# A change to a kernel

A Trainium2 kernel in raw Bass. Each change is traced through the code before it is run; then its result is given, and at the end why.

## The inputs

The reference program's inputs, by name, type and shape:

~~~text
L0_attn_a_x: float32 [4, 512, 128]
L0_attn_a_W: float32 [400, 128]
L0_attn_b_Wi: float32 [128, 128]
L0_attn_b_Wf: float32 [128, 128]
L0_attn_b_Wg: float32 [128, 128]
L0_attn_b_conv_i: float32 [128, 4]
L0_attn_b_conv_f: float32 [128, 4]
L0_attn_b_g_norm_weight: float32 [128]
L0_attn_b_Wo: float32 [128, 128]
L0_ffn_gate_w: float32 [8, 128]
L0_ffn_expert_bias: float32 [8]
L0_ffn_w1: float32 [8, 128, 352]
L0_ffn_w2: float32 [8, 352, 128]
L0_ffn_w3: float32 [8, 128, 352]
~~~

## The kernel

This version passes the check below. Parts that the changes do not touch are left out, as marked.

~~~python
from contextlib import ExitStack
import concourse.bass as bass
from concourse import mybir
F32 = mybir.dt.float32
BF16 = mybir.dt.bfloat16
I32 = mybir.dt.int32
U32 = mybir.dt.uint32
ALU = mybir.AluOpType
ACT = mybir.ActivationFunctionType
AX = mybir.AxisListType
ADD, SUB, MUL = ALU.add, ALU.subtract, ALU.mult
P = 128
B, T, C = 4, 512, 128
NT = B * T // P
TB = T // P
H, HS = 16, 8
VW = HS + 1
GH = 4
NG = H // GH
GROUPS = B * NG
NE, HID = 8, 352
HC = [(0, 128), (128, 128), (256, 96)]
HP = P * len(HC)
TOPK = 2
HT = NT // 2
JOBS = 24
LN_EPS = 1e-5
LOG_EPS = 1e-7
CONV_K = 4
NEG = -1e30
OFF = [(i, j) for i in range(1, TB) for j in range(i)]
PAIR = {ij: n for n, ij in enumerate(OFF + [(j, j) for j in range(TB)])}
NOFF = len(OFF)
UNITS = 10
def unit_plan():
    plan = []
    for r in range(0, GH, 2):
        plan += [("diag", r), ("far", r), ("diag", r + 1), ("far", r + 1), ("mid", r)]
    return plan
PLAN = unit_plan()
def block_at(r, i, j):
    if i == j:
        return PLAN.index(("diag", r)), P * j
    if j == 1:
        return PLAN.index(("mid", r - r % 2)), 256 * (r % 2) + P * (i - 2)
    u = PLAN.index(("far", r))
    return (u, P * (i - 1)) if j == 0 else (u, 384)
def build(nc, x, W, Wi, Wf, Wg, conv_i, conv_f, gnw, Wo, gate_w, ebias, w1, w2, w3, out):
    x_rows = x.rearrange("b (t p) c -> p (b t) c", p=P)
    out_rows = out.rearrange("b (t p) c -> p (b t) c", p=P)
    xr = [nc.dram_tensor(f"routed_rows{hf}", [JOBS * P, C], F32, kind="Internal").ap() for hf in range(2)]
    parts_d = nc.dram_tensor("parts", [2, 2, H, 5, HS, T], BF16, kind="Internal").ap()
    gates_d = nc.dram_tensor("gates", [2, 2, H, 3, T], BF16, kind="Internal").ap()
    yr = [nc.dram_tensor(f"routed_out{hf}", [JOBS * P, C], F32, kind="Internal").ap() for hf in range(2)]
    with ExitStack() as ctx:
        def sb(name, shape, dt=F32):
            return ctx.enter_context(nc.sbuf_tensor(name, shape, dt))
        def sem(name):
            return ctx.enter_context(nc.semaphore(name))
        ps = ctx.enter_context(nc.psum_tensor("ps", [P, 8, 512], F32))
# ... lines 61 to 74 left out
        WT = sb("WT", [P, 3 * C + H])
# ... lines 76 to 101 left out
        def link(ins, sems={"dve": s_dve, "act": s_act, "pool": s_pool}, engs={"dve": nc.vector, "act": nc.scalar, "pool": nc.gpsimd}, who="dve"):
            count[who] += 1
            ins.then_inc(sems[who], 1)
            engs[who].wait_ge(sems[who], count[who])
        def bc(ap, shape):
            return ap.to_broadcast(shape)
        def norm_stats(n, hf):
            v = nc.vector
            t = range(HT * hf, HT * hf + HT)
            for i in t:
                ins = v.bn_stats(st6[:, i, :], xt[:, i, :])
            link(ins)
            for i in t:
                ins = v.bn_aggr(mv[:, i, :], st6[:, i, :])
            ins.then_inc(s_var, 1)
        def norm_root(n, hf):
            g = nc.gpsimd
            t = slice(HT * hf, HT * hf + HT)
            g.wait_ge(s_var, 2 * n + hf + 1)
            link(g.tensor_scalar(lnv[:, t], mv[:, t, 1], LN_EPS, None, ADD), who="pool")
            g.tensor_tensor(lnr[:, t], lnv[:, t], mhalf[:, :], ALU.pow).then_inc(s_std, 1)
        def norm_apply(n, hf):
            v = nc.vector
            if n:
                v.wait_ge(s_xTp, 4 * n - 2 + 2 * hf)
            v.wait_ge(s_std, 2 * n + hf + 1)
            for i in range(HT * hf, HT * hf + HT):
                v.tensor_scalar(xh[:, i, :], xt[:, i, :], mv[:, i, 0:1], lnr[:, i:i + 1], SUB, MUL).then_inc(s_norm, 1)
        def turn_tensor(n, c, bank):
            pe = nc.tensor
            pe.wait_ge(s_norm, NT * n + 4 * c + 4)
            for k in range(4):
                i = 4 * c + k
                ins = pe.transpose(ps[:, bank, P * k:P * k + P], xh[:, i, :], ident[:, :])
            ins.then_inc(s_xTp, 1)
        def turn_scalar(n, c, bank):
            a = nc.scalar
            a.wait_ge(s_xTp, 4 * n + c + 1)
            a.activation(xT[:, 512 * c:512 * c + 512], ps[:, bank, :], ACT.Copy).then_inc(s_xT, 1)
        L8 = sb("L8", [P, HT, NE])
        V8 = sb("V8", [P, HT, NE])
        Q8 = sb("Q8", [P, HT, NE])
        oh = sb("oh", [P, TOPK, HT, NE])
        m1 = sb("m1", [P, HT])
        m2 = sb("m2", [P, HT])
        wts = sb("wts", [P, TOPK, HT])
        chosen = sb("chosen", [P, HT, NE], BF16)
        totE = sb("totE", [P, NE, HT])
# ... lines 150 to 152 left out
        ends = sb("ends", [P, NE])
        first = sb("first", [P, NE])
        cmp16 = sb("cmp16", [P, NE, HT])
        cmpj = sb("cmpj", [P, JOBS, NE])
        slotf = sb("slotf", [P, TOPK, HT])
        slots = sb("slots", [P, 2, TOPK, HT], U32)
        jobf = sb("jobf", [P, JOBS])
        job_expert = sb("job_expert", [P, 2, JOBS], I32)
        room = sb("room", [P, (2 * B + B) * T])
        qk = room[:, 0:2 * B * T].rearrange("p (n b t) -> p n b t", n=2, b=B)
        GT = room[0:H, 2 * B * T:3 * B * T].rearrange("p (b t) -> p b t", b=B)
# ... lines 164 to 168 left out
        def asb(name, shape, dt=F32):
            return att.enter_context(nc.sbuf_tensor(name, shape, dt))
# ... lines 171 to 173 left out
        PP = asb("PP", [P, 2, UNITS, 512])
# ... lines 175 to 190 left out
        QS = asb("QS", [102, 2, 8, T], BF16)
        KS = asb("KS", [102, 2, 8, T], BF16)
        A = asb("A", [P, 4, 512])
        E = asb("E", [P, 4, 512])
        OT = asb("OT", [P, 7, P])
        tmp = asb("tmp", [P, 3, GH, VW])
        YS = asb("YS", [P, TB, H, VW])
        rn = asb("rn", [P, TB, H])
# ... lines 199 to 235 left out
        BK_S, BK_D, BK_OFF, BK_DIA, BK_T = 0, 3, 5, 6, 7
        NCONST = 13
        PARTS, GPARTS = 9, 5
        STACKS = 16 * 8
        STORES = 16 * 10
        def proj_sync():
            sp = nc.sync
            for b in range(B):
                sp.dma_start(xt[:, TB * b:TB * b + TB, :], x_rows[:, TB * b:TB * b + TB, :]).then_inc(s_x, 16)
            sp.dma_start(Wrows[:, :, :], W[0:3 * C, :].rearrange("(n p) c -> p n c", p=P)).then_inc(s_w, 16)
            sp.dma_start(Wgr[:, :], W[3 * C:3 * C + H, :]).then_inc(s_w, 16)
            sp.dma_start(gwr[:, :], gate_w).then_inc(s_w, 16)
            sp.dma_start(ebt[:, :], ebias.partition_broadcast(P)).then_inc(s_eb, 16)
        def fill_sync():
            sp = nc.sync
            sp.wait_ge(s_const, 4)
            for t in (QS, KS):
                rows96 = t[72:96].rearrange("p s h t -> p (s h t)").bitcast(F32).rearrange("p (n c) -> p n c", c=C)
                sp.dma_start(rows96, bc(zeros[0:24, :].unsqueeze(1), [24, rows96.shape[1], C])).then_inc(s_fill, 16)
                gates = t[96:102].rearrange("p s h (n c) -> p (s h n) c", c=P)
                sp.dma_start(gates, bc(onesb[0:6, :].unsqueeze(1), [6, gates.shape[1], P])).then_inc(s_fill, 16)
        def clear_sync():
            sp = nc.sync
            sp.wait_ge(s_const, NCONST)
            for hf in range(2):
                sp.dma_start(xr[hf].rearrange("(p n) c -> p n c", p=P),
                             bc(zeros[:, :].unsqueeze(1), [P, JOBS, C])).then_inc(s_zero, 16)
        def stack_sync(n):
# ... lines 264 to 276 left out
            if n >= 2:
                sp.wait_ge(s_S, UNITS * 2 * (n - 1))
            heads = slice(8 * half, 8 * half + 8)
            for k in range(3):
# ... lines 281 to 290 left out
            def part1(t, v):
                link(g.memset(t[:], v), who="pool")
            def triangle(t, op, fill, base, pattern, cm):
                g.affine_select(out=t[:], in_=t[:], compare_op=op, fill=fill, base=base,
                                pattern=pattern, channel_multiplier=cm).then_inc(s_const, 1)
# ... lines 296 to 321 left out
        def bound_pool(hf):
            g = nc.gpsimd
            g.wait_ge(s_mx, 4 * (hf + 1))
            b2 = slice(2 * hf, 2 * hf + 2)
            g.partition_all_reduce(mxa[:, b2, :].rearrange("p b n -> p (b n)"), mx[:, b2, :].rearrange("p b n -> p (b n)"),
                                   P, bass.bass_isa.ReduceOp.max).then_inc(s_mxa, 1)
        def weights_tensor():
            pe = nc.tensor
            pe.wait_ge(s_const, 1)
            pe.wait_ge(s_w, 48)
            for n in range(3):
                pe.transpose(ps[:, 7, P * n:P * n + P], Wrows[:, n, :], ident[:, :])
            pe.transpose(ps[:, 7, 3 * P:3 * P + H], Wgr[:, :], ident[0:H, 0:H])
            pe.transpose(ps[:, 7, 3 * P + H:3 * P + H + NE], gwr[:, :], ident[0:NE, 0:NE]).then_inc(s_wT, 1)
# ... lines 336 to 392 left out
        def gates_scalar(hf):
            a = nc.scalar
            t = slice(HT * hf, HT * hf + HT)
            a.wait_ge(s_vz, 4 * (hf + 1))
            link(a.activation(az[:, t], z[:, t], ACT.Abs), who="act")
            link(a.activation(az[:, t], az[:, t], ACT.Exp, scale=-1.0), who="act")
            a.activation(az[:, t], az[:, t], ACT.Ln, bias=1.0).then_inc(s_l, 1)
        def decays_scalar(hf):
            a = nc.scalar
            b2 = slice(2 * hf, 2 * hf + 2)
            a.wait_ge(s_dif, hf + 1)
            a.activation(dec[:, b2], dec[:, b2], ACT.Exp).then_inc(s_exp, 1)
            a.activation(rowf[:, b2, 1:TB, :], rowf[:, b2, 1:TB, :], ACT.Exp).then_inc(s_exp, 1)
        def gates_vector(hf):
# ... lines 407 to 409 left out
            v.wait_ge(s_l, hf + 1)
            v.scalar_tensor_tensor(lg[:, t], z[:, t], 0.0, az[:, t], ALU.min, SUB).then_inc(s_lg, 1)
            v.wait_ge(s_gp, hf + 1)
            own, whole = (ps[:, 6, o:o + HT * H].rearrange("p (b t h) -> p b t h", b=2, t=TB) for o in (0, HT * H))
# ... lines 414 to 424 left out
        def gate_rows_vector(b):
            v = nc.vector
            v.wait_ge(s_gTp, b + 1)
            v.tensor_copy(GT[:, b, :], ps[0:H, 7, :]).then_inc(s_gT, 1)
        def bound_vector(hf):
            v = nc.vector
            for b in range(2 * hf, 2 * hf + 2):
                for n in range(2):
                    v.wait_ge(s_qk, 2 * b + n + 1)
                    v.tensor_reduce(mx[:, b, n:n + 1], qk[:, n, b, :], AX.X, ALU.max, apply_absolute_value=True).then_inc(s_mx, 1)
        def bound_scale_vector(hf):
            v = nc.vector
            b2 = slice(2 * hf, 2 * hf + 2)
            v.wait_ge(s_mxa, hf + 1)
            link(v.tensor_scalar(mxa[:, b2, :], mxa[:, b2, :], 1e-8, None, MUL))
            link(v.tensor_tensor(fs[:, b2], mxa[:, b2, 0], mxa[:, b2, 1], MUL))
            link(v.tensor_scalar(fs[:, b2], fs[:, b2], 1e-20, 1e30, ALU.max, ALU.min))
            link(v.reciprocal(fs[:, b2], fs[:, b2]))
            link(v.tensor_scalar(fs[:, b2], fs[:, b2], 1.25, 1.0, MUL, ALU.min))
            v.tensor_scalar(feps[:, b2], fs[:, b2], LOG_EPS, None, MUL).then_inc(s_fs, 1)
        def parts_vector(b, step):
# ... lines 446 to 462 left out
                for n in range(2):
                    v.tensor_copy(pt[:, n, 1, :], rest[:, n, :]).then_inc(s_part, 1)
            elif step == 4:
                v.wait_ge(s_part, done + 7)
                for n in range(2):
                    v.tensor_tensor(pt[:, n, 2, :], rest[:, n, :], pt[:, n, 1, :], SUB).then_inc(s_part, 1)
            elif step == 5:
                if b:
                    v.wait_ge(s_store, STORES * b)
                v.wait_ge(s_gT, b + 1)
                v.tensor_copy(gp[:, 0, 0, :], GT[:, b, :]).then_inc(s_gpart, 1)
            elif step == 6:
                v.wait_ge(s_gpart, gdone + 1)
                v.tensor_tensor(gr[:, :], GT[:, b, :], gp[:, 0, 0, :], SUB).then_inc(s_gpart, 1)
            elif step == 7:
                v.wait_ge(s_gpart, gdone + 2)
                v.tensor_copy(gp[:, 0, 1, :], gr[:, :]).then_inc(s_gpart, 1)
            elif step == 8:
                v.wait_ge(s_gpart, gdone + 3)
                v.tensor_tensor(gp[:, 0, 2, :], gr[:, :], gp[:, 0, 1, :], SUB).then_inc(s_gpart, 1)
            elif step == 9:
                v.wait_ge(s_gpart, gdone + 4)
                v.tensor_scalar(gp[:, 1, :, :], gp[:, 0, :, :], -1.0, None, MUL).then_inc(s_gpart, 1)
        def decayed_pool(b, n):
            g = nc.gpsimd
            if n == 0:
                g.wait_ge(s_exp, 2 * (b // 2) + 2)
                g.wait_ge(s_vz, 2 * b + 2)
                if b >= 2:
                    g.wait_ge(s_pv, UNITS * NG * (b - 1))
            j = (OFF + [(k, k) for k in range(TB)])[n][1]
            if n < NOFF:
                g.tensor_tensor(vp[:, b % 2, n, :, :], va[:, TB * b + j, :, :],
                                bc(dec[:, b, n, :].unsqueeze(2), [P, H, VW]), MUL).then_inc(s_vp, 1)
            else:
                g.tensor_copy(vp[:, b % 2, n, :, :], va[:, TB * b + j, :, :]).then_inc(s_vp, 1)
        LAG = 4
        LAST = UNITS * (GROUPS + 2) + LAG + 4
        def at(U, offset, stage, width=1):
            G, n = divmod(U - offset, UNITS)
            if 0 <= G < GROUPS and n < width:
                stage(G, n)
        def scores_tensor(G, u):
            pe = nc.tensor
            b, g = divmod(G, NG)
            n, half = 2 * b + g // 2, g % 2
            slot = n % 2
            kind, r = PLAN[u]
            U = UNITS * G + u
            if u == 0 and half == 0:
                pe.wait_ge(s_stack[slot], STACKS * (b + 1))
            if U >= 3:
                pe.wait_ge(s_A, U - 2)
            bank = ps[:, BK_S + U % 3, :]
            def block(col, width, r, j, t0):
                h = 4 * half + r
                return pe.matmul(bank[:, col:col + width], KS[0:96, slot, h, P * j:P * j + P],
                                 QS[0:96, slot, h, t0:t0 + width], start=True, stop=True)
            if kind == "diag":
                for j in range(TB):
                    ins = block(P * j, P, r, j, P * j)
            elif kind == "far":
                block(0, 384, r, 0, P)
                ins = block(384, P, r, 2, 3 * P)
            else:
                block(0, 256, r, 1, 2 * P)
                ins = block(256, 256, r + 1, 1, 2 * P)
            ins.then_inc(s_S, 1)
            if kind == "diag":
                hh = GH * G + r
                if hh >= 2:
                    pe.wait_ge(s_E, hh - 1)
                h = 4 * half + r
                dst = ps[:, BK_D + hh % 2, :]
                for j in range(TB):
                    pe.matmul(dst[:, P * j:P * j + P], KS[96:102, slot, h, P * j:P * j + P], QS[96:102, slot, h, P * j:P * j + P],
                              start=(j == 0), stop=False, skip_group_check=True)
                pe.matmul(dst, identb[:, :], negmask[:, :, :].rearrange("p j t -> p (j t)"), start=False, stop=True,
                          skip_group_check=True).then_inc(s_D, 1)
        def sums_tensor(G, n):
            pe = nc.tensor
            b, g = divmod(G, NG)
            i, j = (OFF + [(k, k) for k in range(TB)])[n]
            if n == 0:
                pe.wait_ge(s_vp, len(PAIR) * (b + 1))
                pe.wait_ge(s_Q, UNITS * (G + 1))
                if G:
                    pe.wait_ge(s_Oo, G)
            if n == NOFF:
                pe.wait_ge(s_PD, GH * (G + 1))
                if G:
                    pe.wait_ge(s_Od, G)
            bank = BK_OFF if i != j else BK_DIA
            for r in range(GH):
                u, col = block_at(r, i, j)
                ins = pe.matmul(ps[32 * r:32 * r + VW, bank, P * i:P * i + P], vp[:, b % 2, n, GH * g + r, :],
                                PP[:, G % 2, u, col:col + P], start=(n in (0, NOFF)), stop=False, skip_group_check=True)
            ins.then_inc(s_pv, 1)
        def turn_sums_tensor(G, part2):
            pe = nc.tensor
            if part2:
                pe.wait_ge(s_Y, 2 * G + 1)
                pe.wait_ge(s_Od, G + 1)
            else:
                pe.wait_ge(s_Oo, G + 1)
                if G:
                    pe.wait_ge(s_Y, 2 * G)
            for k in range(4) if part2 else range(3):
                ins = pe.transpose(ps[:, BK_T, P * k:P * k + P], OT[:, (3 if part2 else 0) + k, :], ident[:, :])
            ins.then_inc(s_OT, 1)
        def heads_tensor():
            pe = nc.tensor
            pe.wait_ge(s_gT, B)
            pe.wait_ge(s_vz, 2 * B)
            pe.wait_ge(s_zb, 2)
            pe.wait_ge(s_fill, 64)
            pe.wait_ge(s_const, 8)
            for U in range(LAST):
                if U < UNITS * GROUPS:
                    scores_tensor(*divmod(U, UNITS))
                at(U, UNITS + LAG, lambda G, n: sums_tensor(G, n), UNITS)
                at(U, 2 * UNITS + LAG, lambda G, n: turn_sums_tensor(G, False))
                at(U, 2 * UNITS + LAG + 4, lambda G, n: turn_sums_tensor(G, True))
                prepare_heads_tensor(U)
        def heads_vector():
            v = nc.vector
            v.wait_ge(s_vz, 2 * B)
            for k in (BK_OFF, BK_DIA):
                v.memset(ps[:, k, :], 0.0).then_inc(s_zb, 1)
            for U in range(LAST):
                if U < UNITS * GROUPS:
                    v.wait_ge(s_S, U + 1)
                    if U >= 4:
                        v.wait_ge(s_Q, U - 3)
                    v.tensor_scalar(A[:, U % 4, :].bitcast(I32), ps[:, BK_S + U % 3, :].bitcast(I32),
                                    0x7fffffff, None, ALU.bitwise_and).then_inc(s_A, 1)
                at(U, 2 * UNITS + LAG + 1, lambda G, n: combine_vector(G, False))
                at(U, 2 * UNITS + LAG + 5, lambda G, n: combine_vector(G, True))
                b, k = divmod(U - 1, UNITS * NG)
                if b + 1 < B and k % 2 == 0 and k < 20:
                    parts_vector(b + 1, k // 2)
                for stage in stages_at(IN_HEADS, U):
                    prepare_vector(0, stage)
        def combine_vector(G, part2):
            v = nc.vector
            b, g = divmod(G, NG)
            v.wait_ge(s_OT, 2 * G + 1 + part2)
            turned = ps[:, BK_T, :].rearrange("p (k r c) -> p k r c", r=GH, c=32)[:, :, :, 0:VW]
            hs = slice(GH * g, GH * g + GH)
            if not part2:
                v.tensor_tensor(tmp[:], turned[:, 0:3], bc(rowf[:, b, 1:TB, hs].unsqueeze(3), [P, 3, GH, VW]), MUL).then_inc(s_Y, 1)
                return
            v.wait_ge(s_Y, 2 * G + 1)
            link(v.tensor_copy(YS[:, 0, hs, :], turned[:, 0]))
            v.tensor_tensor(YS[:, 1:TB, hs, :], turned[:, 1:4], tmp[:], ADD).then_inc(s_Y, 1)
            v.wait_ge(s_Y, 2 * G + 2)
            if g == NG - 1:
                link(v.reciprocal(rn[:, :, :], YS[:, :, :, HS]))
                link(v.tensor_tensor(YS[:, :, :, 0:HS], YS[:, :, :, 0:HS], bc(rn[:, :, :].unsqueeze(3), [P, TB, H, HS]), MUL))
                xb = xt[:, TB * b:TB * b + TB, :].rearrange("p t (h d) -> p t h d", h=H)
                v.tensor_tensor(xb, xb, YS[:, :, :, 0:HS], ADD).then_inc(s_xa, 1)
                v.wait_ge(s_xa, b + 1)
        def square_scalar(G, u):
            a = nc.scalar
            b = G // NG
            U = UNITS * G + u
            a.wait_ge(s_A, U + 1)
            if G >= 2 and u == 0:
                a.wait_ge(s_pv, UNITS * (G - 1))
            a.activation(PP[:, G % 2, u, :], A[:, U % 4, :], ACT.Square, bias=feps[:, b:b + 1]).then_inc(s_Q, 1)
        def gate_scalar(G, r):
            a = nc.scalar
            hh = GH * G + r
            a.wait_ge(s_D, hh + 1)
            if hh >= 4:
                a.wait_ge(s_PD, hh - 3)
            a.activation(E[:, hh % 4, :], ps[:, BK_D + hh % 2, :], ACT.Exp).then_inc(s_E, 1)
        def take_sums_scalar(G, diagonal):
            a = nc.scalar
            a.wait_ge(s_pv, UNITS * G + (UNITS if diagonal else NOFF))
            if G:
                a.wait_ge(s_OT, 2 * G - 1 + diagonal)
            if diagonal:
                a.activation(OT[:, 3:7, :].rearrange("p k t -> p (k t)"), ps[:, BK_DIA, :], ACT.Copy).then_inc(s_Od, 1)
            else:
                a.activation(OT[:, 0:3, :].rearrange("p k t -> p (k t)"), ps[:, BK_OFF, P:512], ACT.Copy).then_inc(s_Oo, 1)
        def heads_scalar():
            a = nc.scalar
            a.wait_ge(s_fs, 2)
            for U in range(LAST):
                at(U, 2 * UNITS + LAG - 4, lambda G, n: take_sums_scalar(G, False))
                if U < UNITS * GROUPS:
                    G, u = divmod(U, UNITS)
                    if PLAN[u][0] == "diag":
                        gate_scalar(G, PLAN[u][1])
                    square_scalar(G, u)
                at(U, 2 * UNITS + LAG, lambda G, n: take_sums_scalar(G, True))
                for stage in stages_at(IN_HEADS, U):
                    prepare_scalar(0, stage)
        def heads_pool():
            g = nc.gpsimd
            for G in range(GROUPS):
                for r in range(GH):
                    u = PLAN.index(("diag", r))
                    hh = GH * G + r
                    g.wait_ge(s_E, hh + 1)
                    g.wait_ge(s_Q, UNITS * G + u + 1)
                    w = PP[:, G % 2, u, :]
                    g.tensor_tensor(w, w, E[:, hh % 4, :], MUL).then_inc(s_PD, 1)
                    prepare_heads_pool(UNITS * G + u)
                    n = GH * (G % NG) + r - GH - 2
                    if 0 <= n < len(PAIR) and G // NG + 1 < B:
                        decayed_pool(G // NG + 1, n)
        att.close()
        rows = sb("rows", [P, 4, C])
        rowsT = sb("rowsT", [P, 2, P])
        silu = sb("silu", [P, 2, HP])
        hid = sb("hid", [P, 2, HP])
        ysb = sb("ysb", [P, 4, C])
        wj = sb("wj", [P, 4, 2, HP])
        s_ww = sem("s_ww")
        s_lgp = sem("s_lgp")
        s_rd = sem("s_rd")
        s_re = sem("s_re")
        s_M = sem("s_M")
        s_rank = sem("s_rank")
        s_slot = sem("s_slot")
        s_job = sem("s_job")
        s_rk = sem("s_rk")
        s_scat = [sem("s_scat0"), sem("s_scat1")]
        s_row = [sem(f"s_row{k}") for k in range(4)]
        s_rTp = sem("s_rTp")
        s_rT = sem("s_rT")
        s_AB = sem("s_AB")
        s_silu = sem("s_silu")
        s_hid = sem("s_hid")
        s_pad = sem("s_pad")
        s_wj = sem("s_wj")
        s_yp = sem("s_yp")
        s_y = sem("s_y")
        s_yst = [sem(f"s_yst{k}") for k in range(4)]
        s_gat = [sem(f"s_gat{k}") for k in range(B)]
        s_xm = sem("s_xm")
        PJ = JOBS // 4
        def weights_sync():
            sp = nc.sync
            sp.wait_ge(s_part, PARTS * B)
            sp.wait_ge(s_gpart, GPARTS * B)
            sp.dma_start(w13[:, :, 0, 0:HID], w1.rearrange("e c h -> c e h")).then_inc(s_ww, 16)
            sp.dma_start(w13[:, :, 1, 0:HID], w3.rearrange("e c h -> c e h")).then_inc(s_ww, 16)
            sp.wait_ge(s_store, STORES * B)
            for k, (h0, hw) in enumerate(HC):
                sp.dma_start(w2s[0:hw, :, k, :], w2[:, h0:h0 + hw, :].rearrange("e p c -> p e c")).then_inc(s_ww, 16)
        IN_HEADS = {"stats": 100, "apply": 105, "turn0": 111, "turn1": 121, "logits": 131, "softmax": 132, "exp": 133,
                    "top": 135, "first": 136, "second": 138, "ranks": 141, "slots": 142, "experts": 143, "scale": 145}
        IN_JOBS = {"stats": 0, "apply": 1, "turn0": 3, "turn1": 4, "logits": 5, "softmax": 5, "exp": 6, "top": 7,
                   "first": 7, "second": 8, "ranks": 9, "slots": 10, "experts": 11, "scale": 11}
        LO = 3
        def prep_bank(m):
            return ps[:, BK_T if m == 0 else 4, :]
        def prepare_tensor(m, stage, U=None):
            pe = nc.tensor
            n, hf = 1 + 2 * (m // 2), m % 2
            first_turn = 4 * n + 2 * hf
            if m == 0 and stage in ("turn0", "turn1", "logits", "ranks"):
                pe.wait_ge(s_Y, 2 * ((U - 2 * UNITS - LAG - 5) // UNITS + 1))
            if stage == "turn0":
                if m:
                    pe.wait_ge(s_rk, m)
                if m == 2:
                    pe.wait_ge(s_xT, 12)
                turn_tensor(n, 2 * hf, BK_T if m == 0 else 4)
            if stage == "turn1":
                pe.wait_ge(s_xT, first_turn + 1)
                turn_tensor(n, 2 * hf + 1, BK_T if m == 0 else 4)
            if stage == "logits":
                pe.wait_ge(s_xT, first_turn + 2)
                for i in range(HT):
                    ii = HT * hf + i
                    ins = pe.matmul(prep_bank(m)[:, NE * i:NE * i + NE], xT[:, P * ii:P * ii + P], gwT[:, :], start=True, stop=True)
                ins.then_inc(s_lgp, 1)
            if stage == "ranks":
                pe.wait_ge(s_M, m + 1)
                pe.wait_ge(s_const, NCONST)
                flat = chosen[:].rearrange("p t e -> p (t e)")
                pe.matmul(prep_bank(m)[:, 0:64], trib[:, :], flat, start=True, stop=True)
                pe.matmul(prep_bank(m)[:, 64:128], onesb[:, :], flat, start=True, stop=True).then_inc(s_rank, 1)
        def prepare_heads_tensor(U):
            for stage, place in IN_HEADS.items():
                if U == place:
                    prepare_tensor(0, stage, U)
            for stage, sem_, c in (("turn0", s_xT, 5), ("turn1", s_xT, 6), ("logits", s_rd, 1), ("ranks", s_rk, 1)):
                if U == IN_HEADS[stage] + 2:
                    nc.tensor.wait_ge(sem_, c)
        def prepare_scalar(m, stage):
            a = nc.scalar
            n, hf = 1 + 2 * (m // 2), m % 2
            if stage in ("turn0", "turn1"):
                turn_scalar(n, 2 * hf + int(stage[-1]), BK_T if m == 0 else 4)
            if stage == "exp":
                a.wait_ge(s_rd, m + 1)
                a.activation(L8[:], L8[:], ACT.Exp).then_inc(s_re, 1)
        def stages_at(places, s):
            return [stage for stage, place in places.items() if place == s]
        def prepare_vector(m, stage):
            v = nc.vector
            n, hf = 1 + 2 * (m // 2), m % 2
            ht = slice(HT * hf, HT * hf + HT)
            def e8(ap):
                return bc(ap.unsqueeze(2), [P, HT, NE])
            def iom():
                return bc(iom8[:, :].unsqueeze(1), [P, HT, NE])
            if stage == "stats":
                if m >= 2:
                    v.wait_ge(s_xr, HT * (hf + 1))
                norm_stats(n, hf)
            if stage == "apply":
                norm_apply(n, hf)
            if stage == "softmax":
                v.wait_ge(s_lgp, m + 1)
                if m == 0:
                    v.wait_ge(s_eb, 16)
                    v.wait_ge(s_const, NCONST)
                lgt = prep_bank(m)[:, 0:64].rearrange("p (t e) -> p t e", e=NE)
                link(v.tensor_reduce(m1[:, :], lgt, AX.X, ALU.max))
                v.tensor_tensor(L8[:], lgt, e8(m1[:, :]), SUB).then_inc(s_rd, 1)
            if stage == "top":
                v.wait_ge(s_re, m + 1)
                link(v.tensor_reduce(m1[:, :], L8[:], AX.X, ADD))
                link(v.reciprocal(m1[:, :], m1[:, :]))
                link(v.tensor_tensor(L8[:], L8[:], e8(m1[:, :]), MUL))
                link(v.tensor_tensor(V8[:], L8[:], bc(ebt[:, :].unsqueeze(1), [P, HT, NE]), ADD))
            for k in range(TOPK):
                if stage != ("first", "second")[k]:
                    continue
                link(v.tensor_reduce(m1[:, :], V8[:], AX.X, ALU.max))
                link(v.tensor_tensor(Q8[:], V8[:], e8(m1[:, :]), ALU.is_equal))
                link(v.tensor_tensor(Q8[:], Q8[:], iom(), MUL))
                link(v.tensor_reduce(m2[:, :], Q8[:], AX.X, ALU.min))
                link(v.tensor_tensor(oh[:, k], iom(), e8(m2[:, :]), ALU.is_equal))
                if k == 0:
                    link(v.scalar_tensor_tensor(V8[:], oh[:, 0], NEG, V8[:], MUL, ADD))
                else:
                    v.tensor_tensor(chosen[:], oh[:, 0], oh[:, 1], ADD).then_inc(s_M, 1)
                link(v.tensor_tensor(Q8[:], oh[:, k], L8[:], MUL))
                link(v.tensor_reduce(wts[:, k, :], Q8[:], AX.X, ADD))
            if stage == "slots":
                v.wait_ge(s_rank, m + 1)
                rank = prep_bank(m)[:, 0:64].rearrange("p (t e) -> p t e", e=NE)
                tot = prep_bank(m)[:, 64:128].rearrange("p (t e) -> p e t", e=NE)
                v.tensor_copy(base[:], rank)
                v.tensor_copy(totE[:], tot).then_inc(s_rk, 1)
                v.wait_ge(s_rk, m + 1)
                link(v.tensor_tensor_scan(cumE[:].rearrange("p e t -> p (e t)"), carry1[:].rearrange("p e t -> p (e t)"),
                                          totE[:].rearrange("p e t -> p (e t)"), 0.0, MUL, ADD))
                link(v.tensor_tensor(cmp16[:], bc(cumE[:, :, HT - 1:HT], [P, NE, HT]), bc(io128[:, :].unsqueeze(1), [P, NE, HT]), ALU.is_gt))
                link(v.tensor_reduce(tiles[:, :], cmp16[:], AX.X, ADD))
                link(v.tensor_tensor_scan(ends[:, :], ones[:, 0:NE], tiles[:, :], 0.0, MUL, ADD))
                link(v.tensor_tensor(first[:, :], ends[:, :], tiles[:, :], SUB))
                link(v.tensor_scalar(first[:, :], first[:, :], float(P), None, MUL))
                link(v.tensor_tensor(cumE[:], cumE[:], totE[:], SUB))
                link(v.tensor_tensor(cumE[:], cumE[:], bc(first[:, :].unsqueeze(2), [P, NE, HT]), ADD))
                link(v.tensor_tensor(base[:], base[:], cumE[:].rearrange("p e t -> p t e"), ADD))
            if stage == "experts":
                for k in range(TOPK):
                    link(v.tensor_tensor(Q8[:], oh[:, k], base[:], MUL))
                    link(v.tensor_reduce(slotf[:, k, :], Q8[:], AX.X, ADD))
                if m >= 2:
                    v.wait_ge(s_xm, m - 1)
                link(v.tensor_copy(slots[:, hf], slotf[:]))
                link(v.tensor_tensor(cmpj[:], bc(iojob[:, :].unsqueeze(2), [P, JOBS, NE]), bc(ends[:, :].unsqueeze(1), [P, JOBS, NE]), ALU.is_ge))
                link(v.tensor_reduce(jobf[:, :], cmpj[:], AX.X, ADD))
                link(v.tensor_scalar(jobf[:, :], jobf[:, :], float(NE - 1), None, ALU.min))
                v.tensor_copy(job_expert[:, hf, :], jobf[:, :]).then_inc(s_job, 1)
            if stage == "scale":
                for k in range(TOPK):
                    v.tensor_tensor(xs[k][:, ht, :], xh[:, ht, :], bc(wts[:, k, :].unsqueeze(2), [P, HT, C]), MUL).then_inc(s_slot, 1)
        def pad_pool():
            g = nc.gpsimd
            g.wait_ge(s_part, PARTS * B)
            g.wait_ge(s_gpart, GPARTS * B)
            g.memset(w13[:, :, :, HID:HP], 0.0).then_inc(s_pad, 1)
        def prepare_heads_pool(U):
            if U == UNITS * 10 + 2:
                norm_root(1, 0)
            if U >= UNITS * 14 + 7:
                turn = GH * (U // UNITS - 14) + [u for u in range(UNITS) if PLAN[u][0] == "diag"].index(U % UNITS) - 3
                for r in range(4 * turn, min(4 * turn + 4, TOPK * HT)):
                    scatter_pool(0, *divmod(r, TOPK), first=(r == 0))
        def scatters_pool(m, part=None):
            for r in range(TOPK * HT) if part is None else range(HT * part, HT * part + HT):
                scatter_pool(m, *divmod(r, TOPK), first=(r == 0))
        def scatter_pool(m, i, k, first):
            g, hf = nc.gpsimd, m % 2
            if first:
                g.wait_ge(s_slot, TOPK * (m + 1))
                g.wait_ge(s_job, m + 1)
                g.wait_ge(s_zero, 32)
            g.indirect_dma_start(xr[hf], bass.IndirectOffsetOnAxis(ap=slots[:, hf, k, i:i + 1], axis=0),
                                 xs[k][:, HT * hf + i, :], None).then_inc(s_scat[hf], 16)
        def gather_pool(m):
            g, hf = nc.gpsimd, m % 2
            for k in range(4):
                g.wait_ge(s_yst[k], 16 * PJ * (m + 1))
            for i in range(HT):
                for k in range(TOPK):
                    g.indirect_dma_start(xs[k][:, HT * hf + i, :], None, yr[hf],
                                         bass.IndirectOffsetOnAxis(ap=slots[:, hf, k, i:i + 1], axis=0)).then_inc(s_gat[2 * hf + i // TB], 16)
        def add_vector(m):
            v, hf = nc.vector, m % 2
            for b in range(2 * hf, 2 * hf + 2):
                t = slice(TB * b, TB * b + TB)
                v.wait_ge(s_gat[b], 16 * TOPK * TB * (m // 2 + 1))
                link(v.tensor_tensor(xh[:, t, :], xs[0][:, t, :], xh[:, t, :], ADD))
                ins = v.tensor_tensor(xt[:, t, :], xt[:, t, :], xh[:, t, :], ADD)
            ins.then_inc(s_xm, 1)
            v.wait_ge(s_xm, m + 1)
        def looped(eng, step, lo, hi, last):
            for s in range(4 * lo):
                step(s // 4, s % 4, s)
            with eng.Fori(lo, hi) as q:
                for k in range(4):
                    step(q, k, None)
            for s in range(4 * hi, last + 1):
                step(s // 4, s % 4, s)
        def before(q, k, d):
            return (q - (d - k + 3) // 4, (k - d) % 4)
        def after(q, k):
            return (q, k + 1) if k < 3 else (q + 1, 0)
        def jobs_sync(m):
            sp = nc.sync
            hf = m % 2
            sp.wait_ge(s_scat[hf], 16 * TOPK * HT * (m // 2 + 1))
            def load(q, k):
                sp.wait_ge(s_rTp, JOBS * m + 4 * q + k - 3)
                sp.dma_start(rows[:, k, :], xr[hf][bass.ds((4 * q + k) * P, P), :]).then_inc(s_row[k], 16)
            def store(q, k):
                sp.wait_ge(s_y, JOBS * m + 4 * q + k + 1)
                sp.dma_start(yr[hf][bass.ds((4 * q + k) * P, P), :], ysb[:, k, :]).then_inc(s_yst[k], 16)
            def step(q, k, s):
                if s is None or s < JOBS:
                    if s is None or m or s >= 4:
                        load(q, k)
                    else:
                        sp.dma_start(rows[:, k, :], xr[hf][P * k:P * k + P, :]).then_inc(s_row[k], 16)
                if s is None or s >= 5:
                    store(*before(q, k, 5))
            looped(sp, step, 2, PJ, JOBS + 4)
        def jobs_tensor(m):
            pe = nc.tensor
            hf = m % 2
            pe.wait_ge(s_job, m + 1)
            if m == 0:
                pe.wait_ge(s_ww, 16 * 5)
            def turn(q, k):
                J = JOBS * m + 4 * q + k
                pe.wait_ge(s_row[k], 16 * (PJ * m + q + 1))
                if m or not isinstance(J, int) or J >= 2:
                    pe.wait_ge(s_rT, J - 1)
                pe.transpose(ps[:, 5 + k % 2, 0:P], rows[:, k, :], ident[:, :]).then_inc(s_rTp, 1)
            def up(q, k):
                J = JOBS * m + 4 * q + k
                pe.wait_ge(s_wj, J + 1)
                pe.wait_ge(s_rT, J + 1)
                if m or not isinstance(J, int) or J >= 2:
                    pe.wait_ge(s_hid, J - 1)
                for w in range(2):
                    for c in range(len(HC)):
                        ins = pe.matmul(ps[:, 2 * (k % 2) + w, P * c:P * c + P],
                                        wj[:, k, w, P * c:P * c + P], rowsT[:, k % 2, :],
                                        start=True, stop=True)
                    ins.then_inc(s_AB, 1)
            def down(q, k):
                e = pe.value_load(job_expert[0:1, hf, bass.ds(4 * q + k, 1)], min_val=0, max_val=NE - 1)
                J = JOBS * m + 4 * q + k
                pe.wait_ge(s_hid, J + 1)
                if m or not isinstance(J, int) or J >= 1:
                    pe.wait_ge(s_y, J)
                for c, (h0, hw) in enumerate(HC):
                    ins = pe.matmul(ps[:, 7, 0:P], hid[0:hw, k % 2, P * c:P * c + P], w2s[0:hw, bass.ds(e, 1), c, :].squeeze(1),
                                    start=(c == 0), stop=(c == len(HC) - 1))
                ins.then_inc(s_yp, 1)
            def step(q, k, s):
                for stage in stages_at(IN_JOBS, s) if hf == 0 else []:
                    prepare_tensor(m + 1, stage)
                if m == 1 and s in (JOBS - 2, JOBS):
                    turn_rec_tensor((s - JOBS + 2) // 2)
                if s is None or s < JOBS - 1:
                    turn(*after(q, k))
                if s is None or s < JOBS:
                    up(q, k)
                if s is None or 1 <= s:
                    down(*before(q, k, 1))
            turn(0, 0)
            looped(pe, step, 1 if hf else LO, PJ - 2 if m == 1 else PJ - 1, JOBS)
        def jobs_scalar(m):
            a, hf = nc.scalar, m % 2
            def take_rows(q, k):
                J = JOBS * m + 4 * q + k
                a.wait_ge(s_rTp, J + 1)
                if m or not isinstance(J, int) or J >= 2:
                    a.wait_ge(s_AB, 2 * (J - 1))
                a.activation(rowsT[:, k % 2, :], ps[:, 5 + k % 2, 0:P], ACT.Copy).then_inc(s_rT, 1)
            def gate(q, k):
                J = JOBS * m + 4 * q + k
                a.wait_ge(s_AB, 2 * J + 1)
                if m or not isinstance(J, int) or J >= 2:
                    a.wait_ge(s_hid, J - 1)
                a.activation(silu[:, k % 2, :], ps[:, 2 * (k % 2), 0:HP], ACT.Silu).then_inc(s_silu, 1)
            def take_out(q, k):
                J = JOBS * m + 4 * q + k
                a.wait_ge(s_yp, J + 1)
                if m or not isinstance(J, int) or J >= 4:
                    a.wait_ge(s_yst[k], 16 * (PJ * m + q))
                a.activation(ysb[:, k, :], ps[:, 7, 0:P], ACT.Copy).then_inc(s_y, 1)
            def step(q, k, s):
                for stage in stages_at(IN_JOBS, s) if hf == 0 else []:
                    prepare_scalar(m + 1, stage)
                if m == 1 and s in (JOBS - 2, JOBS):
                    turn_scalar(2, (s - JOBS + 2) // 2, REC_T)
                if s is None or s < JOBS - 1:
                    take_rows(*after(q, k))
                if s is None or s < JOBS:
                    gate(q, k)
                if s is None or s >= 1:
                    take_out(*before(q, k, 1))
            take_rows(0, 0)
            looped(a, step, 1 if hf else LO, PJ - 2 if m == 1 else PJ - 1, JOBS)
        def jobs_vector(m):
            v = nc.vector
            hf = m % 2
            def take_weights(q, k):
                e = v.value_load(job_expert[0:1, hf, bass.ds(4 * q + k, 1)], min_val=0, max_val=NE - 1)
                J = JOBS * m + 4 * q + k
                if m or not isinstance(J, int) or J >= 4:
                    v.wait_ge(s_AB, 2 * (J - 3))
                v.tensor_copy(wj[:, k, :, :].rearrange("p w h -> p (w h)"),
                              w13[:, bass.ds(e, 1), :, :].rearrange("p e w h -> p (e w h)")).then_inc(s_wj, 1)
            def mix(q, k):
                J = JOBS * m + 4 * q + k
                v.wait_ge(s_silu, J + 1)
                v.wait_ge(s_AB, 2 * J + 2)
                if m or not isinstance(J, int) or J >= 2:
                    v.wait_ge(s_yp, J - 1)
                v.tensor_tensor(hid[:, k % 2, :], silu[:, k % 2, :], ps[:, 2 * (k % 2) + 1, 0:HP], MUL).then_inc(s_hid, 1)
            def step(q, k, s):
                if s is None or s < JOBS - 2:
                    take_weights(*after(*after(q, k)))
                mix(q, k)
                for stage in stages_at(IN_JOBS, s) if hf == 0 else []:
                    prepare_vector(m + 1, stage)
                if m == 1 and s == JOBS - 8:
                    add_vector(0)
                if m == 1 and s == JOBS - 6:
                    norm_stats(2, 0)
                if m == 1 and s == JOBS - 4:
                    norm_apply(2, 0)
            v.wait_ge(s_job, m + 1)
            if m == 0:
                v.wait_ge(s_ww, 16 * 5)
                v.wait_ge(s_pad, 1)
            take_weights(0, 0)
            take_weights(0, 1)
            looped(v, step, 1 if hf else LO, PJ - 2 if m == 1 else PJ - 1, JOBS - 1)
        win = sb("win", [P, 3, C])
        wout = sb("wout", [P, C])
        cw = sb("cw", [P, 2, C, CONV_K])
        wtap = sb("wtap", [P, 2, CONV_K, C])
        gn = sb("gn", [P, 1])
        sg = sb("sg", [P, 2, 4, T])
        gi = sb("gi", [P, 2, T])
        rec = sb("rec", [P, 2, T])
        gg = sb("gg", [P, 2, T])
        osq = sb("osq", [P, 2, T])
        og = sb("og", [P, 2, T])
        osb = sb("osb", [P, 2, T])
        msq = sb("msq", [P, B, TB])
        rms = sb("rms", [P, B, TB])
# ... lines 1041 to 1054 left out
        def rec_sync():
            sp = nc.sync
            for k, w in enumerate((Wf, Wi, Wg)):
                sp.dma_start(win[:, k, :], w).then_inc(s_wh, 16)
            sp.dma_start(wout[:, :], Wo).then_inc(s_wh, 16)
            for k, w in enumerate((conv_f, conv_i)):
                sp.dma_start(cw[:, k, :, :].rearrange("p c n -> p (c n)"), w.rearrange("c n -> (c n)").partition_broadcast(P)).then_inc(s_wh, 16)
            sp.dma_start(gn[:, :], gnw.rearrange("(d a) -> d a", a=1)).then_inc(s_wh, 16)
        def taps_pool():
            g = nc.gpsimd
            g.wait_ge(s_wh, 16 * 7)
            for k in range(2):
                for tap in range(CONV_K):
                    g.tensor_tensor(wtap[:, k, tap, :], win[:, k, :], cw[:, k, :, tap], MUL).then_inc(s_wtap, 1)
        def raw_bank(b, k):
            return ps[:, 5 * (b % 2) + k, :]
        REC_T = 4
        def turn_rec_tensor(b):
            pe = nc.tensor
            if b:
                pe.wait_ge(s_xT, 8 + b)
            else:
                pe.wait_ge(s_rk, 2)
            turn_tensor(2, b, REC_T)
# ... lines 1079 to 1092 left out
        def finish_tensor(b):
            pe = nc.tensor
            pe.wait_ge(s_og, b + 1)
            pe.wait_ge(s_osq, b + 1)
            for t in range(TB):
                pe.matmul(raw_bank(b, 1)[:, P * t:P * t + P], og[:, b % 2, P * t:P * t + P], wout[:, :], start=True, stop=True)
            for t in range(TB):
                ins = pe.matmul(raw_bank(b, 0)[:, t:t + 1], osq[:, b % 2, P * t:P * t + P], ones[:, 0:1], start=True, stop=True)
            ins.then_inc(s_ho, 1)
        def sigmoids_scalar(b):
            a = nc.scalar
            a.wait_ge(s_raw, 3 * b + 1)
            if b >= 2:
                a.wait_ge(s_rec, b - 1)
                a.wait_ge(s_gg, b - 1)
            a.activation(sg[:, b % 2, 1, :], raw_bank(b, 0), ACT.Sigmoid, scale=-1.0).then_inc(s_sig, 1)
            a.activation(sg[:, b % 2, 0, :], raw_bank(b, 0), ACT.Sigmoid).then_inc(s_sig, 1)
            a.wait_ge(s_raw, 3 * b + 2)
            a.activation(sg[:, b % 2, 2, :], raw_bank(b, 1), ACT.Sigmoid).then_inc(s_sig, 1)
            a.wait_ge(s_raw, 3 * b + 3)
            a.activation(sg[:, b % 2, 3, :], raw_bank(b, 2), ACT.Sigmoid).then_inc(s_sig, 1)
        def squares_scalar(b):
            a = nc.scalar
            a.wait_ge(s_rec, b + 1)
            if b >= 2:
                a.wait_ge(s_ho, b - 1)
            a.activation(osq[:, b % 2, :], rec[:, b % 2, :], ACT.Square).then_inc(s_osq, 1)
        def take_output_scalar(b):
            a = nc.scalar
            a.wait_ge(s_ho, b + 1)
            if b >= 2:
                a.wait_ge(s_xr, TB * (b - 1))
            a.activation(osb[:, b % 2, :], raw_bank(b, 1), ACT.Copy).then_inc(s_osb, 1)
        def recur_vector(b):
            v = nc.vector
            v.wait_ge(s_sig, 4 * b + 3)
            link(v.tensor_tensor(gi[:, b % 2, :], raw_bank(b, 1), sg[:, b % 2, 2, :], MUL))
            v.tensor_tensor(gi[:, b % 2, :], gi[:, b % 2, :], sg[:, b % 2, 1, :], MUL).then_inc(s_gi, 1)
            v.wait_ge(s_gi, b + 1)
            if b >= 2:
                v.wait_ge(s_osq, b - 1)
                v.wait_ge(s_og, b - 1)
            v.tensor_tensor_scan(rec[:, b % 2, :], sg[:, b % 2, 0, :], gi[:, b % 2, :], 0.0, MUL, ADD).then_inc(s_rec, 1)
            v.wait_ge(s_sig, 4 * b + 4)
            v.scalar_tensor_tensor(gg[:, b % 2, :], raw_bank(b, 2), gn[:, 0:1], sg[:, b % 2, 3, :], MUL, MUL).then_inc(s_gg, 1)
        def output_vector(b):
            v = nc.vector
            v.wait_ge(s_ho, b + 1)
            v.tensor_scalar(msq[:, b, :], raw_bank(b, 0)[:, 0:TB], 1.0 / C, LN_EPS, MUL, ADD).then_inc(s_ms, 1)
            v.wait_ge(s_rt, b + 1)
            v.wait_ge(s_osb, b + 1)
            for t in range(TB):
                i = TB * b + t
                v.scalar_tensor_tensor(xt[:, i, :], osb[:, b % 2, P * t:P * t + P], rms[:, b, t:t + 1], xt[:, i, :], MUL, ADD).then_inc(s_xr, 1)
        def product_pool(b):
            g = nc.gpsimd
            g.wait_ge(s_gg, b + 1)
            g.wait_ge(s_rec, b + 1)
            if b >= 2:
                g.wait_ge(s_ho, b - 1)
            g.tensor_tensor(og[:, b % 2, :], rec[:, b % 2, :], gg[:, b % 2, :], MUL).then_inc(s_og, 1)
        def rms_pool(b):
            g = nc.gpsimd
            g.wait_ge(s_ms, b + 1)
            g.tensor_tensor(rms[:, b, :], msq[:, b, :], mhalf[:, 0:TB], ALU.pow).then_inc(s_rt, 1)
# ... lines 1158 to 1204 left out
        def _(a):
# ... lines 1206 to 1221 left out
            sigmoids_scalar(2)
            prepare_scalar(2, "turn0")
            prepare_scalar(2, "turn1")
            prepare_scalar(2, "exp")
            sigmoids_scalar(3)
            for b in (2, 3):
# ... lines 1228 to 1232 left out
        def _(pe):
# ... lines 1234 to 1248 left out
            project_tensor(2)
            prepare_tensor(2, "turn0")
            prepare_tensor(2, "turn1")
            prepare_tensor(2, "logits")
            project_tensor(3)
            prepare_tensor(2, "ranks")
            finish_tensor(2)
            finish_tensor(3)
# ... lines 1257 to 1261 left out
        def _(v):
# ... lines 1263 to 1287 left out
            output_vector(1)
            for stage in ("stats", "apply"):
                prepare_vector(2, stage)
            recur_vector(2)
            for stage in ("softmax", "top", "first", "second", "slots"):
                prepare_vector(2, stage)
            recur_vector(3)
            for stage in ("experts", "scale"):
                prepare_vector(2, stage)
            output_vector(2)
# ... lines 1298 to 1302 left out
_INS = ['L0_attn_a_x', 'L0_attn_a_W', 'L0_attn_b_Wi', 'L0_attn_b_Wf', 'L0_attn_b_Wg', 'L0_attn_b_conv_i',
        'L0_attn_b_conv_f', 'L0_attn_b_g_norm_weight', 'L0_attn_b_Wo', 'L0_ffn_gate_w', 'L0_ffn_expert_bias',
        'L0_ffn_w1', 'L0_ffn_w2', 'L0_ffn_w3']
def kernel(**inputs):
# ... lines 1307 to 1312 left out
    for name in _INS:
        a = _np.ascontiguousarray(inputs[name])
        arrays[f"in_{name}_dram"] = a
        args.append(nc.dram_tensor(f"in_{name}_dram", a.shape, _mybir.dt.from_np(a.dtype), kind="ExternalInput").ap())
    args.append(nc.dram_tensor("out_0_dram", (B, T, C), F32, kind="ExternalOutput").ap())
# ... lines 1318 to 1321 left out
~~~

## The check

Each version is built for the chip and then run in the instruction-level simulator with its race detector on. The run must end, and the outputs must be finite and agree with the reference within bounds. A version can fail by a data race, a semaphore race, a deadlock, NaN or inf, wrong values, a read of memory that it has not written, or a refusal by the build. The simulator fills memory that was never written with NaN and refuses most reads of bytes that still belong to an earlier tile. The race detector takes semaphore waits and drains, with what follows from them, as order. Queue order serves between TensorE's matmuls and transposes, except in the row-tile case below; on another engine it does not order a compute instruction's write after an earlier compute instruction's read, whatever the distance. It also counts as data races, when nothing orders them, two engines on one PSUM bank and 32-partition quadrant, reads included; two matmuls from different row tiles of one tiling mode into one bank and quadrant; and two Pool instructions in which different Q7 cores both read or both write the same 16 partitions, the cores being counted from each operand's start partition. A wait on an engine's compute instruction covers its earlier compute instructions. Most reads of SBUF or PSUM bytes last written under another tensor's name are refused, padding included.

## Change 1, to the kernel above

~~~diff
--- before.py
+++ after.py
@@ -713,8 +713,8 @@
             sp.wait_ge(s_store, STORES * B)
             for k, (h0, hw) in enumerate(HC):
                 sp.dma_start(w2s[0:hw, :, k, :], w2[:, h0:h0 + hw, :].rearrange("e p c -> p e c")).then_inc(s_ww, 16)
-        IN_HEADS = {"stats": 100, "apply": 105, "turn0": 111, "turn1": 121, "logits": 131, "softmax": 132, "exp": 133,
-                    "top": 135, "first": 136, "second": 138, "ranks": 141, "slots": 142, "experts": 143, "scale": 145}
+        IN_HEADS = {"stats": 100, "apply": 105, "turn0": 110, "turn1": 112, "logits": 120, "softmax": 121, "exp": 122,
+                    "top": 123, "first": 124, "second": 126, "ranks": 130, "slots": 131, "experts": 132, "scale": 134}
         IN_JOBS = {"stats": 0, "apply": 1, "turn0": 3, "turn1": 4, "logits": 5, "softmax": 5, "exp": 6, "top": 7,
                    "first": 7, "second": 8, "ranks": 9, "slots": 10, "experts": 11, "scale": 11}
         LO = 3
@@ -845,9 +845,9 @@
         def prepare_heads_pool(U):
             if U == UNITS * 10 + 2:
                 norm_root(1, 0)
-            if U >= UNITS * 14 + 7:
-                turn = GH * (U // UNITS - 14) + [u for u in range(UNITS) if PLAN[u][0] == "diag"].index(U % UNITS) - 3
-                for r in range(4 * turn, min(4 * turn + 4, TOPK * HT)):
+            if U >= UNITS * 13 + 7:
+                turn = GH * (U // UNITS - 13) + [u for u in range(UNITS) if PLAN[u][0] == "diag"].index(U % UNITS) - 3
+                for r in range(2 * turn, min(2 * turn + 2, TOPK * HT)):
                     scatter_pool(0, *divmod(r, TOPK), first=(r == 0))
         def scatters_pool(m, part=None):
             for r in range(TOPK * HT) if part is None else range(HT * part, HT * part + HT):
~~~

### Trace

1. Hunk 1 moves the `IN_HEADS` places: turn0 111→110, turn1 121→112, logits 120, softmax 121, exp 122, top 123, first 124, second 126, ranks 130, slots 131, experts 132, scale 134. It touches PSUM bank `BK_T` = 7, `xT`, the routing tiles, and s_xTp, s_xT, s_lgp, s_rd, s_re, s_M, s_rank, s_rk, s_slot and s_job. Hunk 2 starts the pool scatters of job 0 at U = 137 instead of 147, two per turn instead of four; it touches `xs`, `slots`, `xr[0]` and s_scat[0].

2. Other users of bank 7 during the heads. `turn_sums_tensor(G, False)` runs at U = 10G+24 and part 2 at 10G+28; `combine_vector` reads at 10G+25 and 10G+29. That leaves a window from 10G+29 until the next write at 10G+34. Near the change the writes fall at U = 104, 108, 114, 118, 124, 128, 134.

3. turn0 at U = 110. The entry wait is s_Y >= 2*((110-25)//10+1) = 18, which combine part 2 of G = 8 meets at U = 109. `turn_tensor(1, 0, 7)` waits s_norm >= 20, which "apply" at 105 supplies. The scalar copy raises s_xT to 5. The tensor queue waits for that at U = 112, ahead of 114, so turn0 fits its window.

4. turn1 at U = 112. Entry waits: s_Y >= 18, s_xT >= 5, s_norm >= 24. All are reachable, and the s_xT wait orders this write after the turn0 copy. The transposes fill bank 7 and raise s_xTp to 6. ScalarE then runs `a.activation(xT[:, 512 * c:512 * c + 512], ps[:, bank, :], ACT.Copy).then_inc(s_xT, 1)` after `square_scalar` of U = 112.

5. Does anything hold the next bank 7 write until that copy ends? The guard `("turn1", s_xT, 6)` is issued when `U == IN_HEADS[stage] + 2`, now 114. In `heads_tensor`, `prepare_heads_tensor(U)` is the last call of a trip. At U = 114, `at(U, 2 * UNITS + LAG, ...)` gives divmod(90, 10) = (9, 0), so `turn_sums_tensor(9, False)` is issued before the guard. Formerly the guard stood at 123, one trip before the write at 124.

6. Could another wait imply s_xT >= 6? `turn_sums_tensor(9, False)` waits s_Oo >= 10 and s_Y >= 18. The tenth s_Oo comes from `take_sums_scalar(9, False)` at scalar U = 110, before the turn1 copy in that queue. At U = 114 `scores_tensor` waits s_A >= 112, that is A of U = 111, which itself needed s_Q >= 108. PLAN[4] is "mid", so no s_E wait is issued; the one at U = 112 was s_E >= 44. At U = 114 `sums_tensor(10, 0)` waits s_Q >= 110 and s_Oo >= 10; s_vp comes from Pool, whose s_Q waits for batch 2's tiles lie far earlier. The turn1 copy follows the 113th s_Q in the scalar queue, so none of these covers it.

7. The pair is therefore a TensorE write of bank 7, columns 0 to 383, against a ScalarE read of all of bank 7, over the same partitions, with no order between them. The Trainium skill's PSUM page says two engines on one bank and quadrant must be kept apart, and hardware does not arbitrate.

8. Could a hang come earlier? Scalar U = 112 needs s_A 113, and its score was issued at tensor U = 112 before turn1's waits. Vector then advances without s_xT. No cycle shows.

9. Later stages. Logits at 120 waits s_Y >= 20 (met at 119), guard s_rd at 122, next write at 124. Ranks at 130 waits s_Y >= 22 (met at 129), guard s_rk at 132, next write at 134. Exp at 122 feeds top at 123, and second at 126 precedes ranks. These windows close.

10. Scatters: U = 137 gives turn 0, G = 14 gives turns 1 to 4, G = 15 gives 5 to 8. Two each covers r = 0..15, all 16. The first waits on s_slot, s_job and s_zero; scale at vector U = 134 precedes it. What `xs` shares is in lines left out.

11. Weighing: the unguarded turn1 window exists in program order whatever the timing, because the guard comes after the write. A race detector that follows waits is forecast to report ScalarE's read of bank 7 against the transposes of `turn_sums_tensor(9, False)`, ahead of any effect on values.

Verdict before the run: it fails with a data race (chance of passing: 4 in 100).

### Result

The version deadlocked.

~~~text
DeadlockException: Deadlock detected!
simulate(): machine quiescent with 10 timeline(s) still parked — deadlock:
  Core 0: PE waits for ACT, ACT waits for PE.
  The program has branches, so an instruction said to be still to come may never run.
  Core 0: PE is stuck at I-4524 (EventSemaphore, just before kernel.py:135): s_xT (Sem113) is 4 and must be >= 5. ACT I-2038 (Activation, kernel.py:140) would add 1, but comes 1 instruction after I-2036, where ACT is stuck; 11 more instructions would add to it.
  Core 0: ACT is stuck at I-2036 (Activation, kernel.py:632): s_pv (Sem147) is 99 and must be >= 100. PE I-4536 (Matmult, kernel.py:558) would add 1, but comes 11 instructions after I-4524, where PE is stuck; 60 more instructions would add to it.
  Core 0: SP is stuck at I-192 (DMACopy, kernel.py:281): s_S (Sem141) is 113 and must be >= 120. PE I-4532 (Matmult, kernel.py:519) would add 1, but comes 7 instructions after I-4524, where PE is stuck; 46 more instructions would add to it.
  Core 0: PL is stuck at I-1011 (TensorTensor, kernel.py:671): s_Q (Sem143) is 110 and must be >= 111. ACT I-2036 (Activation, kernel.py:632) would add 1, but ACT is stuck at it; 49 more instructions would add 
~~~

## Trying a fix

Step 8 missed a cycle. PE waits for s_xT >= 5 in turn1 at U = 112. The copy that gives 5 is ScalarE's turn0 at U = 110, behind `square_scalar(11, 0)`. That call waits for s_pv >= 100, now 99. The hundredth increment is `sums_tensor(9, 9)`, at tensor U = 113 by the offset of 14, behind PE's own wait. Moving turn0 to 110 and turn1 to 112 set this off. With the calls inside each trip left in their order, a repair must wait for no ScalarE copy of U >= 110 before tensor U = 113, and must have both copies done before `turn_sums_tensor(9, False)` writes bank 7 at 114. Turn0 at 109 is ahead of the blocked square; turn1 at 111 puts its guard at 113. This also closes the race of steps 5 to 7, which the deadlock hid. Delaying turn1 alone would leave no window before logits at 120.

~~~diff
--- before.py
+++ after.py
@@ -714,5 +714,5 @@
             for k, (h0, hw) in enumerate(HC):
                 sp.dma_start(w2s[0:hw, :, k, :], w2[:, h0:h0 + hw, :].rearrange("e p c -> p e c")).then_inc(s_ww, 16)
-        IN_HEADS = {"stats": 100, "apply": 105, "turn0": 110, "turn1": 112, "logits": 120, "softmax": 121, "exp": 122,
+        IN_HEADS = {"stats": 100, "apply": 105, "turn0": 109, "turn1": 111, "logits": 120, "softmax": 121, "exp": 122,
                     "top": 123, "first": 124, "second": 126, "ranks": 130, "slots": 131, "experts": 132, "scale": 134}
         IN_JOBS = {"stats": 0, "apply": 1, "turn0": 3, "turn1": 4, "logits": 5, "softmax": 5, "exp": 6, "top": 7,
~~~

At 109 the entry wait s_Y >= 18 is met by vector U = 109, whose inputs PE has already issued, and the copy precedes `square_scalar(11, 0)`. At 113 PE issues the hundredth s_pv before its guard s_xT >= 6, so ScalarE can reach the turn1 copy at 111. The write at 114 then follows both copies. Logits, exp and ranks fit their windows. The remaining risk is the earlier write of `xs` at 134, since its storage is in left-out lines. Chance of passing: 85 in 100.

The patched version passed the check.

The pass bears out the cycle and clears the race that steps 5 to 7 forecast; nothing was run on a chip. The patch cures both, giving up one trip between "apply" and turn0. "Delaying turn1 alone would leave no window" is false: turn1 at 119 fits, so a repair need not have the turn1 copy done before 114, but turn0's guard at 112 would still hang. Another mend, by the code and not run: turn0 at 111, turn1 at 113 with its guard in that trip, after the transposes.

## Why change 1 failed

The deciding rule is from the code: each queue stops at an unmet wait, so a wait must not stand ahead of work that its own supplier needs. In the passing kernel the first s_xT wait of these stages was the guard of turn0, issued after that trip's `sums_tensor`, so ScalarE was free to reach the copy.

A chip would hang too; the Trainium skill's page on debugging hangs names unsatisfiable semaphore waits as a cause.

The trace in hindsight. Step 8 went wrong. It tested only "Scalar U = 112 needs s_A 113" and closed with "No cycle shows", assuming that ScalarE could get there. The extra wait at each group's first unit from G = 2 on, `if G >= 2 and u == 0:`, was never set against turn1's wait.

Step 3 is false for the same reason: "turn0 fits its window" checked the bank and not whether the copy could run. Its "(110-25)//10" also misreads the code: `U - 2 * UNITS - LAG - 5` is U - 29. The quotient is 8 either way, so s_Y >= 18 stands. Step 4 called the waits "reachable"; s_xT >= 5 is not.

Steps 5 to 7 describe a second fault that fits the printed order, but no run shows it, since the deadlock comes first. The patched version lacks it: the guard for s_xT >= 6 now stands a trip ahead of `turn_sums_tensor(9, False)`. Step 11 wrongly ranked that race first.

To carry over. When stages move to other trips of queues that run at an offset from each other, compute for each new wait the trip that supplies it, and check every wait standing ahead of the supplier in its queue, including one that is issued only on some trips, such as at `u == 0`.
